# A change to a kernel

A Trainium2 kernel in raw Bass. Each change is traced through the code before it is run; then its result is given, and at the end why.

## The inputs

From the reference program:

~~~python
kernel_name = 'mk_decoder_postln_d1_seqx_r8_9dc3cb'
~~~

The reference program's inputs, by name, type and shape:

~~~text
x: float32 [4, 256, 256]
ctx_1024: float32 [4, 256, 128]
L0_attn_Wq: float32 [256, 256]
L0_attn_Wk: float32 [256, 256]
L0_attn_Wv: float32 [256, 256]
L0_attn_Wo: float32 [256, 256]
L0_xattn_in_proj_w: float32 [256, 128]
L0_xattn_conv_w: float32 [256, 4]
L0_xattn_conv_b: float32 [256]
L0_xattn_x_proj_w: float32 [40, 256]
L0_xattn_dt_proj_w: float32 [256, 8]
L0_xattn_dt_proj_b: float32 [256]
L0_xattn_A_log: float32 [256, 16]
L0_xattn_D: float32 [256]
L0_ffn_w_router: float32 [256, 8]
L0_ffn_w_gate: float32 [8, 256, 512]
L0_ffn_w_up: float32 [8, 256, 512]
L0_ffn_w_down: float32 [8, 512, 256]
~~~

## The kernel

This version passes the check below. Parts that the changes do not touch are left out, as marked.

~~~python
from contextlib import ExitStack
import concourse.bass as bass
from concourse import mybir
F32 = mybir.dt.float32
F32R = mybir.dt.float32r
BF16 = mybir.dt.bfloat16
U32 = mybir.dt.uint32
I32 = mybir.dt.int32
ALU = mybir.AluOpType
ACT = mybir.ActivationFunctionType
AX_X = mybir.AxisListType.X
P = 128
LN_EPS = 1e-5
MASKED = -1e38
GATE_MULT = 0.5
DOWN_MULT = 0.25
BANK = 512
class Chain:
    def __init__(self, engine, semaphore):
        self.engine, self.semaphore, self.base, self.n = engine, semaphore, 0, 0
    def at(self, base):
        self.base, self.n = base, 0
    def link(self, ins):
        self.n += 1
        ins.then_inc(self.semaphore, 1)
        self.engine.wait_ge(self.semaphore, self.base + self.n)
def carve(tensor, at, *shape):
    n = 1
    for s in shape:
        n *= s
    view = tensor[:, at:at + n]
    if len(shape) > 1:
        names = "abcde"[: len(shape)]
        view = view.rearrange(f"p ({' '.join(names)}) -> p {' '.join(names)}", **dict(zip(names, shape)))
    return view, at + n
# ... lines 36 to 56 left out
):
    B, S, HID = x.shape
    DM = ctx_in.shape[2]
    DI, DC = conv_w.shape
    DS = A_log.shape[1]
    DR = dt_proj_w.shape[1]
    NE, _, INTER = w_gate.shape
    HEADS = 16
    HD = HID // HEADS
    QC = S // P
    FC = HID // P
    NT = B * QC
    T = B * S
    HALVES = DI // P
    IC = INTER // P
    SCORE = P + S
    SCALE = float(HD) ** -0.5
    BC = 2 * DS
    NP = DS // 2
    STEPS = B * NP
    TH = T // BANK
    BH = B // TH
    GROUPS = 4
    GH = HEADS // GROUPS
    TOPK = 2
    PICKS = TOPK * NT
    SLOTS = TOPK * T // P + NE - 1
    EXPERT = 3 * FC * INTER
    EARLY = 5
    SPARE = SLOTS * P
    DA, ST, CR, PR = 3, 5, 4, 8
    assert DM == P and DI == S == HID and QC == FC == HALVES == 2 and HD == 16 and BC == 32 and TH == 2
    with ExitStack() as stack:
        def sb(name, shape, dt=F32):
            return stack.enter_context(nc.sbuf_tensor(name, shape, dt))
        def sem(name):
            return stack.enter_context(nc.semaphore(name))
        def wide(view):
            return view.rearrange("p (o n) -> p o n", o=1)
        x2_rows = nc.dram_tensor("x2_rows", [T, HID], F32)
        z_out = nc.dram_tensor("z_out", [SPARE + TOPK * T, HID], F32)
        c_dram = nc.dram_tensor("c_dram", [DS, T], F32)
# ... lines 99 to 104 left out
        exponent = sb("exponent", [P, QC])
# ... lines 106 to 124 left out
        x_in = sb("x_in", [P, 2, QC, HID])
        x1 = sb("x1", [P, 2, QC, HID])
        gx = sb("gx", [P, 2, QC, HID])
        y_sb = sb("y_sb", [P, 2, HALVES, S])
        x_sb = sb("x_sb", [P, NT, HID])
        x2T = sb("x2T", [P, FC, S])
        stats = sb("stats", [P, QC, 6])
        mv = sb("mv", [P, 2, QC, 2])
        rstd = sb("rstd", [P, 2, QC])
        logits = sb("logits", [P, NT, NE])
        top_idx = sb("top_idx", [P, NT, 8], U32)
        slot_expert = sb("slot_expert", [P, SLOTS], I32)
        row_out = sb("row_out", [P, SLOTS], U32)
        row_in = sb("row_in", [P, SLOTS], U32)
        q_m = sb("q_m", [P, 2, FC, S])
        k_sb = sb("k_sb", [P, FC, S])
# ... lines 141 to 149 left out
        def gate_up_of(e, i):
            return experts[:, e, i * FC * INTER:(i + 1) * FC * INTER].rearrange("p o (k n) -> p (o k) n", k=FC)
        def down_of(e):
            return experts[:, e, 2 * FC * INTER:].rearrange("p o (k n) -> p (o k) n", k=IC)
# ... lines 154 to 181 left out
        XG, YG = 3, 3
# ... lines 183 to 221 left out
        psS = stack.enter_context(nc.psum_tensor("psS", [P, 4, BANK], F32))
        psD = stack.enter_context(nc.psum_tensor("psD", [P, 2, BANK], F32))
        psB, psY = psD[:, 0, :], psD[:, 1, :]
        psT = stack.enter_context(nc.psum_tensor("psT", [P, BANK], F32))
        psO = stack.enter_context(nc.psum_tensor("psO", [P, BANK], F32))
        def halves(view):
            return view.rearrange("p (h s) -> p h s", h=HALVES)
        def y_bank(s):
            return (psO if s % 2 else psY)[:, 0:HID]
        def pick(r):
            return rows32_b[:, r:r + 1].broadcast_to([3 * BC, P])
        def two(bank):
            return bank.rearrange("p (k n) -> p k n", k=2)
        def head_of(G, r):
            g = G % GROUPS
            return 8 * (g // 2) + 2 * r + g % 2
# ... lines 238 to 278 left out
        def _(sp):
# ... lines 280 to 291 left out
            def load_x(b):
                if b >= 2:
                    sp.wait_ge(res_rdy, b - 1)
                sp.dma_start(x_in[:, b % 2], x[b].rearrange("(q p) d -> p q d", p=P)).then_inc(ld_x[b % 2], 16)
# ... lines 296 to 303 left out
            def load_c(g):
                b, m = divmod(g, NP)
                if g >= CR:
                    sp.wait_ge(hC_rdy, g - CR + 1)
                rows = c_dram[2 * m:2 * m + 2, b * S:(b + 1) * S].rearrange("(o n) s -> o n s", o=1)
                sp.dma_start(c_rows[:, g % CR], rows.broadcast_to([P, 2, S])).then_inc(ld_c[g % CR], 16)
            def load_expert(e):
                for i, w in enumerate((w_gate, w_up)):
                    sp.dma_start(gate_up_of(slice(e, e + 1), i),
                                 w[e].rearrange("(k p) n -> p k n", p=P)).then_inc(ld_expert, 16)
                sp.dma_start(down_of(slice(e, e + 1)),
                             w_down[e].rearrange("(k p) n -> p k n", p=P)).then_inc(ld_expert, 16)
            def keep_x2(b):
                sp.wait_ge(x2_rdy, b + 1)
                sp.dma_start(x2_rows[:].rearrange("(t p) n -> p t n", p=P)[:, 2 * b:2 * b + QC, :],
                             x_sb[:, 2 * b:2 * b + QC, :]).then_inc(x2_kept, 16)
            for g in range(CR):
                load_c(g)
# ... lines 322 to 345 left out
            for t in range(NT):
                sp.wait_ge(final_rdy, t + 1)
                sp.dma_start(
                    out.rearrange("b (q p) d -> p (b q) d", p=P)[:, t, :], x_sb[:, t, :]
# ... lines 350 to 352 left out
        def _(pool):
# ... lines 354 to 372 left out
            def split_bc(th):
                cols = slice(th * BANK, (th + 1) * BANK)
                mid, low = slice(BC, 2 * BC), slice(2 * BC, 3 * BC)
                pool.wait_ge(bc_rest_rdy, th + 1)
                link(pool.tensor_copy(bc_parts[mid, cols], bc_r[mid, cols]))
                link(pool.tensor_copy(bc_parts[low, cols], bc_r[low, cols]))
                pool.tensor_tensor(bc_parts[low, cols], bc_r[low, cols], bc_parts[low, cols],
                                   ALU.subtract).then_inc(bc_rdy, 1)
                pool.wait_ge(bc_rdy, th + 1)
            pool.wait_ge(zeroed, 2 + DA)
            pool.wait_ge(ones_rdy, 1)
            for th in range(TH):
                split_bc(th)
            def inverse_deviation(k, n):
                pool.wait_ge(var_rdy, k + 1)
                pool.tensor_tensor(rstd[:, n], rstd[:, n], exponent[:], ALU.pow).then_inc(rstd_rdy, 1)
            def multiply_c(g):
                pool.wait_ge(ld_c[g % CR], 16 * (g // CR + 1))
                pool.wait_ge(scanned, 2 * g + 2)
                pool.tensor_tensor(states[:, g % ST], states[:, g % ST], c_rows[:, g % CR].rearrange(
                    "p n (o s) -> p n o s", o=1).broadcast_to([P, 2, HALVES, S]), ALU.mult).then_inc(hC_rdy, 1)
                pool.wait_ge(hC_rdy, g + 1)
                pool.tensor_tensor(states[:, g % ST, 0], states[:, g % ST, 0], states[:, g % ST, 1],
                                   ALU.add).then_inc(pair_rdy, 1)
                pool.wait_ge(pair_rdy, g + 1)
                b, m = divmod(g, NP)
                if m == 0:
                    pool.wait_ge(skip_rdy, HALVES * (b + 1))
                else:
                    pool.wait_ge(y_sum, g)
                pool.tensor_tensor(y_sb[:, b % 2], y_sb[:, b % 2], states[:, g % ST, 0], ALU.add).then_inc(y_sum, 1)
            link(pool.memset(exponent[:], -0.5))
            for b in range(B):
                for m in range(NP):
                    if m == 0 and b > 0:
                        inverse_deviation(2 * (b - 1), 0)
                    multiply_c(NP * b + m)
                    if m == 3 and b > 0:
                        inverse_deviation(2 * (b - 1) + 1, 1)
                    elif m == NP - 2 and b == B - 1:
                        inverse_deviation(2 * b, 0)
                    elif m == 1 and b == 0:
                        link(pool.memset(lower[:], 1.0))
                        link(pool.affine_select(out=lower[:], in_=lower[:], compare_op=ALU.is_gt, fill=0.0, base=0,
                                                pattern=[[1, P]], channel_multiplier=-1))
                        link(pool.memset(ones_b[:], 1.0))
                        link(pool.memset(ones8[:], 1.0))
                    elif m == 2 and b == 0:
                        for row, step in ((iota_row, 1), (steps128, P), (iota8, 1)):
                            link(pool.iota(row[:], pattern=[[step, row.shape[1]]], base=0, channel_multiplier=0,
                                           allow_small_or_imprecise_dtypes=True))
                        link(pool.iota(spare_rows[:], pattern=[[P, SLOTS]], base=0, channel_multiplier=1,
                                       allow_small_or_imprecise_dtypes=True))
                        pool.iota(iota_col[:], pattern=[[0, 1]], base=0, channel_multiplier=1,
                                  allow_small_or_imprecise_dtypes=True).then_inc(consts_b, 1)
                        pool.wait_ge(consts_b, 1)
            inverse_deviation(2 * B - 1, 1)
            pool.wait_ge(in_slot_rdy, 1)
            pool.tensor_tensor(marks[:, 1], in_slot, iota_row[:, SLOTS:SLOTS + PICKS].rearrange(
                "p (k o) -> p k o", o=1).broadcast_to([P, PICKS, SLOTS]), ALU.mult).then_inc(marks_pool, 1)
            def gather(s):
                if s >= XG:
                    pool.wait_ge(xgT_ps, s - XG + 1)
                pool.indirect_dma_start(
                    out=x_rows[:, s % XG], out_offset=None, in_=x2_rows[:],
                    in_offset=bass.IndirectOffsetOnAxis(ap=row_in[:, s:s + 1], axis=0)).then_inc(gathered[s % XG], 16)
            def scatter(s):
                pool.wait_ge(y_rdy, s + 1)
                pool.indirect_dma_start(
                    out=z_out[:], out_offset=bass.IndirectOffsetOnAxis(ap=row_out[:, s:s + 1], axis=0),
                    in_=y_rows[:, s % YG], in_offset=None).then_inc(z_stored[s % YG], 16)
            pool.wait_ge(x2_kept, 16 * B)
            pool.wait_ge(rows_rdy, 1)
            for s in range(XG):
                gather(s)
            pool.wait_ge(rows_rdy, 2)
            for s in range(SLOTS):
                if s + XG < SLOTS:
                    gather(s + XG)
                scatter(s)
            for t in range(NT // QC):
                inverse_deviation(2 * B + t, t % 2)
        @block.scalar
        def _(act):
            for th in range(TH):
                act.wait_ge(ctxT_ps, th + 1)
                act.copy(ctxT[:, BH * th:BH * (th + 1), DC - 1:],
                         psS[:, th, :].rearrange("p (b s) -> p b s", b=BH)).then_inc(ctxT_rdy, 1)
            def activate_conv(th, half):
                i = th * HALVES + half
                act.wait_ge(conv_ps, i + 1)
                act.wait_ge(ld_small, 16 * 4)
                act.activation(u_sb[:, BH * th:BH * (th + 1), half, :], psS[:, i, :].rearrange("p (b s) -> p b s", b=BH),
                               ACT.Silu, bias=vec_sb[:, 0, half:half + 1]).then_inc(u_rdy, 1)
            def take_xdbl(th):
                cols = slice(th * BANK, (th + 1) * BANK)
                bank = psO if th else psT
                act.wait_ge(xdbl_ps, th + 1)
                if th == 0:
                    act.wait_ge(zeroed, 2)
                act.copy(dt_lo[0:DR, cols], bank[3 * BC:3 * BC + DR, :]).then_inc(dt_rdy, 1)
                act.wait_ge(bc_rest_rdy, th + 1)
                act.mul(bc_half[0:BC, cols], bank[0:BC, :], 0.5).then_inc(half_rdy, 1)
            def take_wT(i):
                act.wait_ge(wT_ps, i + 1)
                act.copy(wT[:, i], two(psB if i == 1 else psY)).then_inc(wT_rdy, 1)
            def softplus_parts(th):
                for half in range(HALVES):
                    i = th * HALVES + half
                    act.wait_ge(delta_ps, i + 1)
                    act.activation(e_abs[:, th, half], psS[:, i, :], ACT.Abs).then_inc(abs_rdy, 1)
                act.wait_ge(abs_rdy, HALVES * (th + 1))
                act.activation(e_abs[:, th], e_abs[:, th], ACT.Exp, scale=-1.0).then_inc(act_chain, 1)
                act.wait_ge(act_chain, th + 1)
                act.activation(e_one[:, th], e_abs[:, th], ACT.Identity, bias=1.0).then_inc(exp1_rdy, 1)
                act.activation(e_log[:, th], e_abs[:, th], ACT.Ln, bias=1.0).then_inc(log_rdy, 1)
            for half in range(HALVES):
                activate_conv(0, half)
# ... lines 491 to 501 left out
            def skip(b):
                if b >= 2:
                    act.wait_ge(gatedT_ps, b - 1)
                for half in range(HALVES):
                    act.activation(y_sb[:, b % 2, half], u_sb[:, b, half], ACT.Identity,
                                   scale=vec_sb[:, 1, half:half + 1]).then_inc(skip_rdy, 1)
            def decay(g):
                b, m = divmod(g, NP)
                if g >= DA:
                    act.wait_ge(scanned, 2 * (g - DA) + 2)
                else:
                    act.wait_ge(zeroed, 2 + DA)
                for n in range(2):
                    for half in range(HALVES):
                        act.activation(dA[:, g % DA, n, half, 1:], delta[:, b, half, 1:], ACT.Exp,
                                       scale=A_sb[:, half, 2 * m + n:2 * m + n + 1]).then_inc(dA_rdy, 1)
            def take_xT(b):
                act.wait_ge(xT_ps, b + 1)
                act.copy(xT, two(psT[:] if b == 0 else psS[:, 0, :])).then_inc(xT_rdy, 1)
            def take_q(b):
                act.wait_ge(q_ps, b + 1)
                bank = psO[:] if b == 0 else psS[:, 1, :]
                for a in range(2):
                    act.mul(q_m[:, a], two(bank), hmask[:, a:a + 1]).then_inc(q_rdy, 1)
            def take_k(b):
                act.wait_ge(k_ps, b + 1)
                act.copy(k_sb[:], two(psT[:] if b == 0 else psS[:, 2, :])).then_inc(k_rdy, 1)
            def take_v(b):
                act.wait_ge(v_ps, b + 1)
                act.wait_ge(ones_rdy, 1)
                bank = two(psO[:] if b == 0 else psS[:, 3, :])
                for q in range(QC):
                    ins = act.copy(v_sb[:, q, :, 0:HD], bank[:, q].rearrange("p (h d) -> p h d", d=HD))
                ins.then_inc(v_rdy, 1)
            def exponentials(G, r):
                H = GH * G + r
                act.wait_ge(max_rdy, G + 1)
                if G >= 2:
                    act.wait_ge(probT_ps, 3 * (G - 1))
                act.activation(probs_q[:, H % PR, 0:P], psS[:, r, 0:P], ACT.Exp, bias=negmax[:, G % 2, 0, r:r + 1])
                act.activation(probs_q[:, H % PR, P:], psS[:, r, P:SCORE], ACT.Exp,
                               bias=negmax[:, G % 2, 1, r:r + 1]).then_inc(prob_rdy, 1)
            def take_probT(G, j):
                act.wait_ge(probT_ps, 3 * G + j + 1)
                if G > 0:
                    act.wait_ge(pv_ps, G)
                act.copy(probT[:, j], psT[:].rearrange("p (h n) -> p h n", h=GH)).then_inc(psT_taken, 1)
            def take_o(G):
                act.wait_ge(pv_ps, G + 1)
                act.copy(oT_sb[:], psO[:, 0:S]).then_inc(o_rdy, 1)
            def take_oT(b):
                act.wait_ge(oT_ps, b + 1)
                act.copy(hT, two(psT[:])).then_inc(psT_taken, 1)
            def half_tanh(b):
                act.wait_ge(x1_rdy, b + 1)
                act.activation(gx[:, b % 2], x1[:, b % 2], ACT.Tanh, scale=0.5).then_inc(tanh_rdy, 1)
            def take_x2T(b):
                act.wait_ge(x2T_ps, b + 1)
                act.copy(x2T[:], two(psT[:])).then_inc(psT_taken, 1)
            act.wait_ge(du_rdy, 1)
            decay(0)
            decay(1)
            softplus_parts(1)
            take_xT(0)
            act.wait_ge(pick_rdy, 2)
            take_q(0)
# ... lines 568 to 573 left out
            for b in range(B):
                f = b - 1
                for m in range(NP):
# ... lines 577 to 581 left out
                    G = GROUPS * b + m
                    for r in range(GH):
                        if 1 <= m <= 4 and r < 3:
                            take_probT(G - 1, r)
                        if m < GROUPS:
                            exponentials(G, r)
                    if 1 <= m <= 4:
                        take_o(G - 1)
                    if m == 0 and f >= 0:
                        half_tanh(f)
                    elif m == 4 and b + 1 < B:
                        take_xT(b + 1)
                        if b >= 1:
                            skip(b + 1)
                    elif m == 5 and f >= 0:
                        take_x2T(f)
                    elif m == 6:
                        if b + 1 < B:
                            take_q(b + 1)
                        take_oT(b)
                    elif m == 7 and b + 1 < B:
                        take_k(b + 1)
                        take_v(b + 1)
            half_tanh(B - 1)
            take_x2T(B - 1)
            act.wait_ge(shifted, 1)
            act.activation(probs[:], probs[:], ACT.Exp).then_inc(lexp_rdy, 1)
            act.wait_ge(in_slot_rdy, 1)
            act.activation(marks[:, 0], in_slot, ACT.Identity, scale=iota_col[:]).then_inc(marks_act, 1)
            def take_rows(s):
                act.wait_ge(xgT_ps, s + 1)
                if s >= 2:
                    act.wait_ge(up_ps, s - 1)
                act.copy(xgT[:, s % 2], psT[:, 0:FC * P].rearrange("p (k n) -> p k n", k=FC)).then_inc(xgT_rdy, 1)
            def gate(s):
                act.wait_ge(gate_ps, s + 1)
                if s >= 2:
                    act.wait_ge(h_rdy, s - 1)
                act.activation(silu_g[:, s % 2], psS[:, s % 2, :], ACT.Silu, scale=GATE_MULT).then_inc(silu_rdy, 1)
            def take_y(s):
                act.wait_ge(down_ps, s + 1)
                if s >= YG:
                    act.wait_ge(z_stored[s % YG], 16 * (s // YG))
                act.copy(y_rows[:, s % YG], y_bank(s)).then_inc(y_rdy, 1)
            take_rows(0)
            for s in range(SLOTS):
                gate(s)
                if s + 1 < SLOTS:
                    take_rows(s + 1)
                if s > 0:
                    take_y(s - 1)
            take_y(SLOTS - 1)
        @block.vector
        def _(dve):
            chain = Chain(dve, dve_chain)
            link = chain.link
            dve.wait_ge(consts, 1)
            dve.wait_ge(ld_win, 32)
            for k in range(DC):
                for h in range(HALVES):
                    ins = dve.tensor_scalar(win_k[:, k, h], win_raw[:, h], convw_sb[:, h, k:k + 1], None, ALU.mult)
            ins.then_inc(wk_rdy, 1)
            link(dve.tensor_tensor(rows32[:], ident[0:3 * BC, 0:BC], ident[0:3 * BC, BC:2 * BC], ALU.add))
# ... lines 645 to 647 left out
            link(dve.tensor_reduce(hmask[:], hsum[:].rearrange("p (g a) -> p a g", a=2), AX_X, ALU.add))
            dve.tensor_scalar(hmask[:], hmask[:], SCALE, None, ALU.mult).then_inc(pick_rdy, 1)
            for i in range(2):
                dve.wait_ge(winT_ps, i + 1)
# ... lines 652 to 659 left out
            dve.wait_ge(ld_small, 16 * 4)
            dve.tensor_scalar(vec_sb[:, 1, :], vec_sb[:, 1, :], 0.5, None, ALU.mult).then_inc(D_rdy, 1)
            def take_bc(th):
                cols = slice(th * BANK, (th + 1) * BANK)
                bank = (psO if th else psT)[0:3 * BC, :]
                dve.wait_ge(xdbl_ps, th + 1)
                dve.tensor_copy(bc_parts[:, cols], bank).then_inc(bc_hi_rdy, 1)
                dve.wait_ge(bc_hi_rdy, th + 1)
                dve.tensor_tensor(bc_r[0:3 * BC, cols], bank, bc_parts[:, cols], ALU.subtract).then_inc(bc_rest_rdy, 1)
            def steps(th):
                b = slice(BH * th, BH * (th + 1))
# ... lines 671 to 682 left out
                link(ins)
                dve.tensor_tensor(du[:, b], delta[:, b], u_sb[:, b], ALU.mult).then_inc(du_rdy, 1)
            take_bc(0)
            take_bc(1)
# ... lines 687 to 690 left out
            def multiply_b(g):
                b, m = divmod(g, NP)
                if m == 0 and b % BH == 0:
                    dve.wait_ge(du_rdy, b // BH + 1)
                for n in range(2):
                    dve.wait_ge(b_ps, 2 * g + n + 1)
                    dve.tensor_tensor(halves(psD[:, n, :]), du[:, b], halves(psD[:, n, :]), ALU.mult).then_inc(b_used, 1)
            def scan(g):
                if g >= ST:
                    dve.wait_ge(y_sum, g - ST + 1)
                for n in range(2):
                    dve.wait_ge(b_used, 2 * g + n + 1)
                    dve.wait_ge(dA_rdy, 4 * g + 2 * n + 2)
                    dve.tensor_tensor_scan(
                        states[:, g % ST, n].rearrange("p h s -> p (h s)"), dA[:, g % DA, n].rearrange("p h s -> p (h s)"),
                        psD[:, n, :], 0.0, ALU.mult, ALU.add).then_inc(scanned, 1)
            def maxima(G):
                dve.wait_ge(score_ps, G + 1)
                dve.tensor_reduce(negmax[:, G % 2, 0], psS[:, :, 0:P], AX_X, ALU.max, negate=True)
                dve.tensor_reduce(negmax[:, G % 2, 1], psS[:, :, P:SCORE], AX_X, ALU.max, negate=True).then_inc(max_rdy, 1)
            def normalise(G):
                t, a = divmod(G % GROUPS, 2)
                dve.wait_ge(oback_ps, G + 1)
                back = psO[:, S:].rearrange("p (q r d) -> p q r d", q=QC, d=BC)
                link(dve.reciprocal(recip[:], back[:, :, :, HD]))
                dve.tensor_tensor(
                    o_sb[:, :, t * P:(t + 1) * P].rearrange("p q (r a d) -> p q r a d", a=2, d=HD)[:, :, :, a],
                    back[:, :, :, 0:HD], recip[:].rearrange("p q (r o) -> p q r o", o=1).broadcast_to([P, QC, GH, HD]),
                    ALU.mult).then_inc(norm_rdy, 1)
            def norm_stats(src, n=0):
                for q in range(QC):
                    dve.bn_stats(stats[:, q], src(q))
                dve.drain()
                for q in range(QC):
                    ins = dve.bn_aggr(mv[:, n, q], stats[:, q])
                link(ins)
                dve.tensor_scalar(rstd[:, n], mv[:, n, :, 1], LN_EPS, None, ALU.add).then_inc(var_rdy, 1)
            def norm_apply(k, src, n=0):
                dve.wait_ge(rstd_rdy, k + 1)
                for q in range(QC):
                    ins = dve.tensor_scalar(src(q), src(q), mv[:, n, q, 0:1], rstd[:, n, q:q + 1], ALU.subtract, ALU.mult)
                return ins
            def x1_of(b):
                return lambda q: x1[:, b % 2, q]
            def tiles(t):
                return lambda q: x_sb[:, 2 * t + q]
            def residual(b):
                dve.wait_ge(attn_ps, b + 1)
                dve.tensor_tensor(x1[:, b % 2], two(psS[:, 0, :]), x_in[:, b % 2], ALU.add).then_inc(res_rdy, 1)
                dve.wait_ge(res_rdy, b + 1)
                norm_stats(x1_of(b), 0)
            def gating(b):
                dve.wait_ge(tanh_rdy, b + 1)
                link(dve.scalar_tensor_tensor(out=gx[:, b % 2], in0=gx[:, b % 2], scalar=1.0, in1=x1[:, b % 2],
                                              op0=ALU.add, op1=ALU.mult))
            def gate_output(b):
                dve.wait_ge(y_sum, NP * (b + 1))
                dve.tensor_tensor(y_sb[:, b % 2], y_sb[:, b % 2], gx[:, b % 2], ALU.mult).then_inc(gated_rdy, 1)
            def add_gated(b):
                dve.wait_ge(gatedT_ps, b + 1)
                dve.tensor_tensor(x_sb[:, 2 * b:2 * b + 2], two(psT[:]), x1[:, b % 2], ALU.add).then_inc(psT_taken, 1)
                dve.wait_ge(psT_taken, taken["gated", b])
                norm_stats(tiles(b), 1)
            def take_logits(b):
                dve.wait_ge(logit_ps, b + 1)
                dve.tensor_copy(logits[:, 2 * b:2 * b + QC, :],
                                psT[:, 0:QC * NE].rearrange("p (t e) -> p t e", t=QC)).then_inc(psT_taken, 1)
            for b in range(B):
                f = b - 1
                for m in range(NP):
# ... lines 761 to 763 left out
                    if g == 0:
                        steps(1)
                    if m == 3 and f >= 0:
                        add_gated(f)
                    if m < GROUPS:
                        maxima(GROUPS * b + m)
                    if 2 <= m <= 5:
                        normalise(GROUPS * b + m - 2)
                    if m == 0 and f >= 0:
                        norm_apply(2 * f, x1_of(f), 0).then_inc(x1_rdy, 1)
                    elif m == 1 and f >= 0:
                        gating(f)
                        gate_output(f)
                    elif m == 4 and f >= 0:
                        norm_apply(2 * f + 1, tiles(f), 1).then_inc(x2_rdy, 1)
                    elif m == 6:
                        if f >= 0:
                            take_logits(f)
                        if b == B - 1:
                            residual(b)
                    elif m == 7:
                        if b < B - 1:
                            residual(b)
                        else:
                            norm_apply(2 * b, x1_of(b), 0).then_inc(x1_rdy, 1)
                            gating(b)
            gate_output(B - 1)
            add_gated(B - 1)
            norm_apply(2 * B - 1, tiles(B - 1), 1).then_inc(x2_rdy, 1)
            take_logits(B - 1)
            def per_expert(view):
                return view.rearrange("p (t o) -> p t o", o=1).broadcast_to([P, NT, NE])
            def router():
                dve.wait_ge(psT_taken, taken["logit", B - 1])
                link(dve.tensor_reduce(small[:, 0, :], logits[:], AX_X, ALU.max))
                dve.tensor_tensor(probs[:], logits[:], per_expert(small[:, 0, :]), ALU.subtract).then_inc(shifted, 1)
                dve.wait_ge(lexp_rdy, 1)
                dve.wait_ge(consts_b, 1)
# ... lines 802 to 816 left out
                dve.memset(picks_b[:, NT], 0.0)
                dve.tensor_tensor(picks_b[:, 0:NT], picked[:, 0], picked[:, 1], ALU.add).then_inc(picks_rdy, 1)
            def place_rows():
                dve.wait_ge(rank_ps, 1)
# ... lines 821 to 849 left out
                link(dve.tensor_reduce(slot_e, reached, AX_X, ALU.add))
                dve.tensor_scalar(slot_expert[:], slot_e, float(NE - 1), None, ALU.min).then_inc(slots_rdy, 1)
                dve.wait_ge(rows_ps, 1)
                found = psY[:, 0:2 * SLOTS].rearrange("p (l s) -> p l s", l=2)
# ... lines 854 to 857 left out
                link(dve.tensor_tensor(plane, plane, row_f, ALU.add))
                dve.tensor_scalar(row_in[:], plane, -float(SPARE), 0.0, ALU.add, ALU.max).then_inc(rows_rdy, 1)
                dve.tensor_tensor(row_out[:], row_f, spare_rows[:], ALU.max).then_inc(rows_rdy, 1)
            def take_hidden(s):
                dve.wait_ge(hgT_ps, s + 1)
                if s >= 2:
                    dve.wait_ge(down_ps, s - 1)
                dve.tensor_copy(hgT[:, s % 2], psB.rearrange("p (c n) -> p c n", c=IC)).then_inc(hgT_rdy, 1)
            def hidden(s):
                dve.wait_ge(silu_rdy, s + 1)
                dve.wait_ge(up_ps, s + 1)
                if s >= 2:
                    dve.wait_ge(hgT_ps, s - 1)
                dve.tensor_tensor(h_f[:, s % 2], silu_g[:, s % 2], psS[:, 2 + s % 2, :], ALU.mult).then_inc(h_rdy, 1)
            router()
            place_rows()
# ... lines 874 to 878 left out
            def combine(t):
                dve.wait_ge(ld_z[t], 32)
                for i in range(TOPK):
                    for q in range(QC):
                        at = 2 * t + q
                        ins = dve.scalar_tensor_tensor(out=x_sb[:, at], in0=z_rows[i][:, at], scalar=top_val[:, at, i:i + 1],
                                                       in1=x_sb[:, at], op0=ALU.mult, op1=ALU.add)
                    link(ins)
                norm_stats(tiles(t), t % 2)
            def final_apply(t):
                norm_apply(2 * B + t, tiles(t), t % 2).then_inc(final_rdy, 2)
            combine(0)
            for t in range(1, NT // QC):
                combine(t)
                final_apply(t - 1)
            final_apply(NT // QC - 1)
        @block.tensor
        def _(pe):
            pe.wait_ge(consts, 1)
            pe.wait_ge(ld_ctx, 16)
            for i in range(TH):
                for j in range(4):
# ... lines 901 to 914 left out
            def convolve(th, half):
                if th == 0 and half == 0:
                    pe.wait_ge(ctxT_rdy, 2)
                    pe.wait_ge(winT_rdy, 2)
                    pe.wait_ge(zeroed, 1)
                for k in range(DC):
                    ins = pe.matmul(psS[:, th * HALVES + half, :], winT[:, k, half * P:(half + 1) * P],
                                    ctxT[:, BH * th:BH * (th + 1), k:k + S], start=(k == 0), stop=(k == DC - 1))
                ins.then_inc(conv_ps, 1)
            def transpose_w(i):
                if i >= 2:
                    pe.wait_ge(wT_rdy, 2 * i - 3)
                bank = psB if i == 1 else psY
                for k in range(FC):
                    for c in range(FC):
                        ins = pe.transpose(bank[:, k * HID + c * P:k * HID + (c + 1) * P], w_raw[:, i, c, k * P:(k + 1) * P],
                                           ident[:])
                ins.then_inc(wT_ps, 1)
            def project_u(th):
                pe.wait_ge(u_rdy, HALVES * (th + 1))
                pe.wait_ge(ssmT_rdy, 1)
                bank = psO if th else psT
                for half in range(HALVES):
                    ins = pe.matmul(bank[0:3 * BC + DR, :], xpT[:, half, :], u_sb[:, BH * th:BH * (th + 1), half, :],
                                    start=(half == 0), stop=(half == HALVES - 1))
                ins.then_inc(xdbl_ps, 1)
            def project_dt(th):
                pe.wait_ge(dt_rdy, th + 1)
                for half in range(HALVES):
                    pe.matmul(psS[:, th * HALVES + half, :], dtwT[0:DR + 1, half * P:(half + 1) * P],
                              dt_lo[0:DR + 1, th * BANK:(th + 1) * BANK], start=True, stop=True).then_inc(delta_ps, 1)
# ... lines 946 to 958 left out
            def transpose_x(b):
                pe.wait_ge(ld_x[b % 2], 16 * (b // 2 + 1))
                bank = psT[:] if b == 0 else psS[:, 0, :]
                for q in range(QC):
                    for k in range(FC):
                        ins = pe.transpose(bank[:, k * S + q * P:k * S + (q + 1) * P],
                                           x_in[:, b % 2, q, k * P:(k + 1) * P], ident[:])
                ins.then_inc(xT_ps, 1)
            def project_qk(b, i, c, bank, done):
                if c == 0:
                    pe.wait_ge(xT_rdy, b + 1)
                for k in range(FC):
                    ins = pe.matmul(bank[:, c * S:(c + 1) * S], wT[:, i, k, c * P:(c + 1) * P], xT[:, k, :],
                                    start=(k == 0), stop=(k == FC - 1))
                if c == FC - 1:
                    ins.then_inc(done, 1)
            def project_v(b, q, bank):
                for k in range(FC):
                    ins = pe.matmul(bank[:, q * HID:(q + 1) * HID], xT[:, k, q * P:(q + 1) * P], wT[:, 2, k, :],
                                    start=(k == 0), stop=(k == FC - 1))
                if q == QC - 1:
                    ins.then_inc(v_ps, 1)
            def broadcast_b(g, n):
                b, m = divmod(g, NP)
                if g == BH * NP:
                    pe.wait_ge(bc_rdy, 2)
                if g > 0:
                    pe.wait_ge(scanned, 2 * (g - 1) + n + 1)
                pe.matmul(halves(psD[:, n, :]), pick(2 * m + n), wide(bc_parts[:, b * S:(b + 1) * S]).broadcast_to(
                    [3 * BC, HALVES, S]), start=True, stop=True).then_inc(b_ps, 1)
# ... lines 989 to 1014 left out
            def take_turn(use):
                if taken[use] > 1:
                    pe.wait_ge(psT_taken, taken[use] - 1)
            def transpose_probs(G, j):
                if j == 0:
                    pe.wait_ge(prob_rdy, GH * (G + 1))
                take_turn(("prob", 3 * G + j))
                for r in range(GH):
                    ins = pe.transpose(psT[:, r * P:(r + 1) * P], probs_q[:, (GH * G + r) % PR, j * P:(j + 1) * P], ident[:])
                ins.then_inc(probT_ps, 1)
            def weigh_values(G):
                if G > 0:
                    pe.wait_ge(norm_rdy, G)
                for k in range(QC):
                    pe.wait_ge(psT_taken, taken["prob", 3 * G + 1 + k])
                    for r in range(GH):
                        out_ps = psO[32 * r:32 * r + BC, k * P:S].rearrange("p (j n) -> p j n", n=P)
                        ins = pe.matmul(out_ps, v_sb[:, k, head_of(G, r), :], probT[:, 2 * k:2 + k, r, :], start=(k == 0),
                                        stop=True, skip_group_check=True)
                ins.then_inc(pv_ps, 1)
            def turn_back(G):
                pe.wait_ge(o_rdy, G + 1)
                for q in range(QC):
                    ins = pe.transpose(psO[:, S + q * P:S + (q + 1) * P], oT_sb[:, q * P:(q + 1) * P], ident[:])
                ins.then_inc(oback_ps, 1)
            def transpose_o(b):
                pe.wait_ge(norm_rdy, GROUPS * (b + 1))
                take_turn(("oT", b))
                for t in range(FC):
                    for q in range(QC):
                        ins = pe.transpose(psT[:, t * S + q * P:t * S + (q + 1) * P], o_sb[:, q, t * P:(t + 1) * P], ident[:])
                ins.then_inc(oT_ps, 1)
            def project_out(b):
                pe.wait_ge(psT_taken, taken["oT", b])
                if b + 1 < B:
                    pe.wait_ge(xT_rdy, b + 2)
                else:
                    pe.wait_ge(prob_rdy, GROUPS * GH * B)
                for q in range(QC):
                    for k in range(FC):
                        ins = pe.matmul(psS[:, 0, q * HID:(q + 1) * HID], hT[:, k, q * P:(q + 1) * P], wT[:, 3, k, :],
                                        start=(k == 0), stop=(k == FC - 1))
                ins.then_inc(attn_ps, 1)
            def transpose_gated(b):
                pe.wait_ge(gated_rdy, b + 1)
                take_turn(("gated", b))
                for q in range(QC):
                    for k in range(HALVES):
                        ins = pe.transpose(psT[:, q * HID + k * P:q * HID + (k + 1) * P],
                                           y_sb[:, b % 2, k, q * P:(q + 1) * P], ident[:])
                ins.then_inc(gatedT_ps, 1)
            def transpose_x2(b):
                pe.wait_ge(x2_rdy, b + 1)
                take_turn(("x2T", b))
                for q in range(QC):
                    for k in range(FC):
                        ins = pe.transpose(psT[:, k * S + q * P:k * S + (q + 1) * P],
                                           x_sb[:, 2 * b + q, k * P:(k + 1) * P], ident[:])
                ins.then_inc(x2T_ps, 1)
            def route(b):
                take_turn(("logit", b))
                for q in range(QC):
                    for k in range(FC):
                        ins = pe.matmul(psT[:, q * NE:(q + 1) * NE], x2T[:, k, q * P:(q + 1) * P], wr_sb[:, k, :],
                                        start=(k == 0), stop=(k == FC - 1))
                ins.then_inc(logit_ps, 1)
# ... lines 1081 to 1096 left out
            for b in range(B):
                f = b - 1
                for m in range(NP):
                    g = NP * b + m
                    G = GROUPS * b + m
# ... lines 1102 to 1152 left out
            def rank_picks():
                pe.wait_ge(picks_rdy, 1)
                out_ps = psB[:, 0:(NT + 1) * NE].rearrange("p (t e) -> p t e", e=NE)
                pe.matmul(out_ps, lower[:], picks_b, start=True, stop=True)
                for t in range(NT):
                    ins = pe.matmul(out_ps[:, t + 1:], ones_b[:], picks_b[:, t:t + 1].broadcast_to([P, NT - t, NE]),
                                    start=False, stop=True, skip_group_check=True)
                ins.then_inc(rank_ps, 1)
            def invert_places():
                pe.wait_ge(marks_act, 1)
                pe.wait_ge(marks_pool, 1)
                for k in range(PICKS):
                    if k % 4 == 0:
                        pe.wait_ge(in_tile_rdy, k // 4 + 1)
                    ins = pe.matmul(psY[:, 0:2 * SLOTS], in_tile[:, k], marks[:, :, k], start=(k == 0),
                                    stop=(k == PICKS - 1))
                ins.then_inc(rows_ps, 1)
            def expert_of(s):
                return pe.value_load(slot_expert[0:1, s:s + 1], min_val=0, max_val=NE - 1)
            def transpose_rows(s):
                pe.wait_ge(gathered[s % XG], 16 * (s // XG + 1))
                if s > 0:
                    pe.wait_ge(xgT_rdy, s)
                for k in range(FC):
                    ins = pe.transpose(psT[:, k * P:(k + 1) * P], x_rows[:, s % XG, k * P:(k + 1) * P], ident[:])
                ins.then_inc(xgT_ps, 1)
            def project(s, e, i, bank, done):
                for k in range(FC):
                    ins = pe.matmul(psS[:, bank, :], xgT[:, s % 2, k, :], gate_up_of(bass.ds(e, 1), i)[:, k, :],
                                    start=(k == 0), stop=(k == FC - 1))
                ins.then_inc(done, 1)
            def transpose_hidden(s):
                pe.wait_ge(h_rdy, s + 1)
                if s > 0:
                    pe.wait_ge(hgT_rdy, s)
                for c in range(IC):
                    ins = pe.transpose(psB[:, c * P:(c + 1) * P], h_f[:, s % 2, c * P:(c + 1) * P], ident[:])
                ins.then_inc(hgT_ps, 1)
            def down(s, e):
                pe.wait_ge(hgT_rdy, s + 1)
                if s >= 2:
                    pe.wait_ge(y_rdy, s - 1)
                for c in range(IC):
                    ins = pe.matmul(y_bank(s), hgT[:, s % 2, c, :], down_of(bass.ds(e, 1))[:, c, :], start=(c == 0),
                                    stop=(c == IC - 1))
                ins.then_inc(down_ps, 1)
# ... lines 1199 to 1220 left out
_INS = ['x', 'ctx_1024', 'L0_attn_Wq', 'L0_attn_Wk', 'L0_attn_Wv', 'L0_attn_Wo', 'L0_xattn_in_proj_w',
        'L0_xattn_conv_w', 'L0_xattn_conv_b', 'L0_xattn_x_proj_w', 'L0_xattn_dt_proj_w', 'L0_xattn_dt_proj_b',
        'L0_xattn_A_log', 'L0_xattn_D', 'L0_ffn_w_router', 'L0_ffn_w_gate', 'L0_ffn_w_up', 'L0_ffn_w_down']
_OUTS = [((4, 256, 256), 'float32')]
def kernel(**inputs):
# ... lines 1226 to 1231 left out
    for name in _INS:
        a = _np.ascontiguousarray(inputs[name])
        arrays[f"in_{name}_dram"] = a
        args.append(nc.dram_tensor(f"in_{name}_dram", a.shape, _mybir.dt.from_np(a.dtype), kind="ExternalInput").ap())
    for i, (shape, dtype) in enumerate(_OUTS):
        dt = _mybir.dt.from_np(_np.dtype(dtype))
        args.append(nc.dram_tensor(f"out_{i}_dram", shape, dt, kind="ExternalOutput").ap())
# ... lines 1239 to 1243 left out
~~~

## The check

Each version is built for the chip and then run in the instruction-level simulator with its race detector on. The run must end, and the outputs must be finite and agree with the reference within bounds. A version can fail by a data race, a semaphore race, a deadlock, NaN or inf, wrong values, a read of memory that it has not written, or a refusal by the build. The simulator fills memory that was never written with NaN and refuses most reads of bytes that still belong to an earlier tile.

## Change 1, to the kernel above

~~~diff
--- before.py
+++ after.py
@@ -131,6 +131,7 @@
         stats = sb("stats", [P, QC, 6])
         mv = sb("mv", [P, 2, QC, 2])
         rstd = sb("rstd", [P, 2, QC])
+        shift = sb("shift", [P, 2, QC])
         logits = sb("logits", [P, NT, NE])
         top_idx = sb("top_idx", [P, NT, 8], U32)
         slot_expert = sb("slot_expert", [P, SLOTS], I32)
@@ -383,9 +384,14 @@
             pool.wait_ge(ones_rdy, 1)
             for th in range(TH):
                 split_bc(th)
-            def inverse_deviation(k, n):
+            def inverse_deviation(k, n, done, count):
+                if count > 0:
+                    pool.wait_ge(done, count)
                 pool.wait_ge(var_rdy, k + 1)
-                pool.tensor_tensor(rstd[:, n], rstd[:, n], exponent[:], ALU.pow).then_inc(rstd_rdy, 1)
+                pool.tensor_scalar(shift[:, n], mv[:, n, :, 0], -1.0, None, ALU.mult)
+                link(pool.tensor_scalar(rstd[:, n], mv[:, n, :, 1], LN_EPS, None, ALU.add))
+                link(pool.tensor_tensor(rstd[:, n], rstd[:, n], exponent[:], ALU.pow))
+                pool.tensor_tensor(shift[:, n], shift[:, n], rstd[:, n], ALU.mult).then_inc(rstd_rdy, 1)
             def multiply_c(g):
                 pool.wait_ge(ld_c[g % CR], 16 * (g // CR + 1))
                 pool.wait_ge(scanned, 2 * g + 2)
@@ -405,12 +411,12 @@
             for b in range(B):
                 for m in range(NP):
                     if m == 0 and b > 0:
-                        inverse_deviation(2 * (b - 1), 0)
+                        inverse_deviation(2 * (b - 1), 0, x1_rdy, b - 1)
                     multiply_c(NP * b + m)
                     if m == 3 and b > 0:
-                        inverse_deviation(2 * (b - 1) + 1, 1)
+                        inverse_deviation(2 * (b - 1) + 1, 1, x2_rdy, b - 1)
                     elif m == NP - 2 and b == B - 1:
-                        inverse_deviation(2 * b, 0)
+                        inverse_deviation(2 * b, 0, x1_rdy, b)
                     elif m == 1 and b == 0:
                         link(pool.memset(lower[:], 1.0))
                         link(pool.affine_select(out=lower[:], in_=lower[:], compare_op=ALU.is_gt, fill=0.0, base=0,
@@ -426,7 +432,7 @@
                         pool.iota(iota_col[:], pattern=[[0, 1]], base=0, channel_multiplier=1,
                                   allow_small_or_imprecise_dtypes=True).then_inc(consts_b, 1)
                         pool.wait_ge(consts_b, 1)
-            inverse_deviation(2 * B - 1, 1)
+            inverse_deviation(2 * B - 1, 1, x2_rdy, B - 1)
             pool.wait_ge(in_slot_rdy, 1)
             pool.tensor_tensor(marks[:, 1], in_slot, iota_row[:, SLOTS:SLOTS + PICKS].rearrange(
                 "p (k o) -> p k o", o=1).broadcast_to([P, PICKS, SLOTS]), ALU.mult).then_inc(marks_pool, 1)
@@ -451,7 +457,10 @@
                     gather(s + XG)
                 scatter(s)
             for t in range(NT // QC):
-                inverse_deviation(2 * B + t, t % 2)
+                if t < 2:
+                    inverse_deviation(2 * B + t, t, x2_rdy, B)
+                else:
+                    inverse_deviation(2 * B + t, t % 2, final_rdy, 2 * (t - 1))
         @block.scalar
         def _(act):
             for th in range(TH):
@@ -552,6 +561,15 @@
             def take_oT(b):
                 act.wait_ge(oT_ps, b + 1)
                 act.copy(hT, two(psT[:])).then_inc(psT_taken, 1)
+            def normalise_rows(k, src, n, done, count):
+                act.wait_ge(rstd_rdy, k + 1)
+                for q in range(QC):
+                    ins = act.activation(src(q), src(q), ACT.Identity, bias=shift[:, n, q:q + 1], scale=rstd[:, n, q:q + 1])
+                ins.then_inc(done, count)
+            def x1_of(b):
+                return lambda q: x1[:, b % 2, q]
+            def tiles(t):
+                return lambda q: x_sb[:, 2 * t + q]
             def half_tanh(b):
                 act.wait_ge(x1_rdy, b + 1)
                 act.activation(gx[:, b % 2], x1[:, b % 2], ACT.Tanh, scale=0.5).then_inc(tanh_rdy, 1)
@@ -588,10 +606,14 @@
                     if 1 <= m <= 4:
                         take_o(G - 1)
                     if m == 0 and f >= 0:
+                        normalise_rows(2 * f, x1_of(f), 0, x1_rdy, 1)
                         half_tanh(f)
-                    elif m == 4 and b + 1 < B:
-                        take_xT(b + 1)
-                        if b >= 1:
+                    elif m == 4:
+                        if f >= 0:
+                            normalise_rows(2 * f + 1, tiles(f), 1, x2_rdy, 1)
+                        if b + 1 < B:
+                            take_xT(b + 1)
+                        if 1 <= b < B - 1:
                             skip(b + 1)
                     elif m == 5 and f >= 0:
                         take_x2T(f)
@@ -602,7 +624,9 @@
                     elif m == 7 and b + 1 < B:
                         take_k(b + 1)
                         take_v(b + 1)
+            normalise_rows(2 * (B - 1), x1_of(B - 1), 0, x1_rdy, 1)
             half_tanh(B - 1)
+            normalise_rows(2 * B - 1, tiles(B - 1), 1, x2_rdy, 1)
             take_x2T(B - 1)
             act.wait_ge(shifted, 1)
             act.activation(probs[:], probs[:], ACT.Exp).then_inc(lexp_rdy, 1)
@@ -631,6 +655,8 @@
                 if s > 0:
                     take_y(s - 1)
             take_y(SLOTS - 1)
+            for t in range(NT // QC):
+                normalise_rows(2 * B + t, tiles(t), t % 2, final_rdy, 2)
         @block.vector
         def _(dve):
             chain = Chain(dve, dve_chain)
@@ -717,19 +743,15 @@
                     o_sb[:, :, t * P:(t + 1) * P].rearrange("p q (r a d) -> p q r a d", a=2, d=HD)[:, :, :, a],
                     back[:, :, :, 0:HD], recip[:].rearrange("p q (r o) -> p q r o", o=1).broadcast_to([P, QC, GH, HD]),
                     ALU.mult).then_inc(norm_rdy, 1)
-            def norm_stats(src, n=0):
+            def norm_stats(k, src, n=0):
+                if k >= 2:
+                    dve.wait_ge(rstd_rdy, k - 1)
                 for q in range(QC):
                     dve.bn_stats(stats[:, q], src(q))
                 dve.drain()
                 for q in range(QC):
                     ins = dve.bn_aggr(mv[:, n, q], stats[:, q])
-                link(ins)
-                dve.tensor_scalar(rstd[:, n], mv[:, n, :, 1], LN_EPS, None, ALU.add).then_inc(var_rdy, 1)
-            def norm_apply(k, src, n=0):
-                dve.wait_ge(rstd_rdy, k + 1)
-                for q in range(QC):
-                    ins = dve.tensor_scalar(src(q), src(q), mv[:, n, q, 0:1], rstd[:, n, q:q + 1], ALU.subtract, ALU.mult)
-                return ins
+                ins.then_inc(var_rdy, 1)
             def x1_of(b):
                 return lambda q: x1[:, b % 2, q]
             def tiles(t):
@@ -738,7 +760,7 @@
                 dve.wait_ge(attn_ps, b + 1)
                 dve.tensor_tensor(x1[:, b % 2], two(psS[:, 0, :]), x_in[:, b % 2], ALU.add).then_inc(res_rdy, 1)
                 dve.wait_ge(res_rdy, b + 1)
-                norm_stats(x1_of(b), 0)
+                norm_stats(2 * b, x1_of(b), 0)
             def gating(b):
                 dve.wait_ge(tanh_rdy, b + 1)
                 link(dve.scalar_tensor_tensor(out=gx[:, b % 2], in0=gx[:, b % 2], scalar=1.0, in1=x1[:, b % 2],
@@ -750,7 +772,7 @@
                 dve.wait_ge(gatedT_ps, b + 1)
                 dve.tensor_tensor(x_sb[:, 2 * b:2 * b + 2], two(psT[:]), x1[:, b % 2], ALU.add).then_inc(psT_taken, 1)
                 dve.wait_ge(psT_taken, taken["gated", b])
-                norm_stats(tiles(b), 1)
+                norm_stats(2 * b + 1, tiles(b), 1)
             def take_logits(b):
                 dve.wait_ge(logit_ps, b + 1)
                 dve.tensor_copy(logits[:, 2 * b:2 * b + QC, :],
@@ -769,13 +791,9 @@
                         maxima(GROUPS * b + m)
                     if 2 <= m <= 5:
                         normalise(GROUPS * b + m - 2)
-                    if m == 0 and f >= 0:
-                        norm_apply(2 * f, x1_of(f), 0).then_inc(x1_rdy, 1)
-                    elif m == 1 and f >= 0:
+                    if m == 1 and f >= 0:
                         gating(f)
                         gate_output(f)
-                    elif m == 4 and f >= 0:
-                        norm_apply(2 * f + 1, tiles(f), 1).then_inc(x2_rdy, 1)
                     elif m == 6:
                         if f >= 0:
                             take_logits(f)
@@ -785,11 +803,9 @@
                         if b < B - 1:
                             residual(b)
                         else:
-                            norm_apply(2 * b, x1_of(b), 0).then_inc(x1_rdy, 1)
                             gating(b)
             gate_output(B - 1)
             add_gated(B - 1)
-            norm_apply(2 * B - 1, tiles(B - 1), 1).then_inc(x2_rdy, 1)
             take_logits(B - 1)
             def per_expert(view):
                 return view.rearrange("p (t o) -> p t o", o=1).broadcast_to([P, NT, NE])
@@ -884,14 +900,9 @@
                         ins = dve.scalar_tensor_tensor(out=x_sb[:, at], in0=z_rows[i][:, at], scalar=top_val[:, at, i:i + 1],
                                                        in1=x_sb[:, at], op0=ALU.mult, op1=ALU.add)
                     link(ins)
-                norm_stats(tiles(t), t % 2)
-            def final_apply(t):
-                norm_apply(2 * B + t, tiles(t), t % 2).then_inc(final_rdy, 2)
-            combine(0)
-            for t in range(1, NT // QC):
+                norm_stats(2 * B + t, tiles(t), t % 2)
+            for t in range(NT // QC):
                 combine(t)
-                final_apply(t - 1)
-            final_apply(NT // QC - 1)
         @block.tensor
         def _(pe):
             pe.wait_ge(consts, 1)
~~~

### Trace

1. The diff, hunk by hunk.
- `shift` is a new SBUF tensor, [P, 2, QC] F32, 16 bytes per partition.
- Pool `inverse_deviation` gains `done, count`. It reads `mv`, writes `shift` and `rstd`, and increments `rstd_rdy` on its last instruction.
- The Pool call sites pass `x1_rdy`, `x2_rdy` or `final_rdy` with counts.
- ACT gains `normalise_rows`, in place on `x1` or `x_sb`, called at m == 0, at m == 4, after the loop and after `take_y(SLOTS - 1)`. The m == 4 branch is regrouped.
- DVE `norm_stats` takes k, waits on `rstd_rdy` for k >= 2, and increments `var_rdy` on the last `bn_aggr`. `norm_apply` and `final_apply` go.

2. Does the order of k agree on all three engines? B = 4, NP = 8, NT // QC = 4. Pool calls k = 0, 1 in b = 1; 2, 3 in b = 2; 4, 5, 6 in b = 3; then 7; then 8 to 11. DVE runs k = 0 at b = 0, m = 7; 1 at b = 1, m = 3; and so on, with 6 at b = 3, m = 6, then 7, then 8 to 11. ACT runs the same sequence. `rstd_rdy` and `var_rdy` each have one printed incrementing engine, so value k + 1 names exactly call k.

3. Is `shift` written before Pool multiplies it? The first `tensor_scalar` has no link. The next two instructions are linked, and the Pool waits for both. The Trainium skill warns that consecutive Pool instructions do not synchronise different cores. Here each core reads only its own 16 partitions, and starts an instruction after finishing its share of the previous one. Completion of the second instruction needs all eight cores, so every core has finished the first. The `link` waits therefore also cover `shift`. `rstd` goes add, link, pow, link, multiply, so each read has a wait in front.

4. Is `mv` safe in both directions? `ins.then_inc(var_rdy, 1)` sits on the q = 1 `bn_aggr`; q = 0 is earlier on the strict-FIFO DVE queue. Pool waits `var_rdy, k + 1` before reading. For overwriting, `dve.wait_ge(rstd_rdy, k - 1)` means call k - 2, the previous user of plane n, has finished. At k = 2 the value is 1, so call 0 is done; at k = 11 the value is 10, so call 9 is done. The plane is k % 2 throughout.

The lost `link` after `bn_aggr` leaves `stats` to be checked. The next `bn_stats` always follows a DVE wait on a later DVE instruction: `res_rdy` in `residual`, `psT_taken` in `add_gated`, or the link in `combine`. That closes the reuse of `stats`.

5. Can Pool overwrite `rstd` or `shift` while ACT still reads them? The previous reader of plane n is `normalise_rows(k - 2)`.
- k = 2f waits `x1_rdy >= f`, which call 2(f - 1) supplies. For f = 0 there is no reader and the wait is skipped. For k = 6 the passed count is b = 3.
- k = 2f + 1 waits `x2_rdy >= f`. For k = 7 the count is 3, supplied by call 5.
- k = 8 reuses the plane of k = 6 and waits `x2_rdy >= 4`; ACT runs call 7 after call 6 and `half_tanh`, and its queue is strict FIFO. k = 9 also waits 4.
- k = 10 waits `final_rdy >= 2`, from call 8; k = 11 waits 4, from call 9.

All counts hold.

6. Does ACT's in-place write collide with DVE on `x1`? DVE `bn_stats` reads precede `var_rdy`, then Pool, then `rstd_rdy, k + 1`, then ACT. `half_tanh` waits `x1_rdy, b + 1`, and `gating` waits `tanh_rdy, b + 1`, so DVE's later reads in `gating` and `add_gated` are after the write.

Did the old DVE increment of `x1_rdy` protect `gx`? `half_tanh(f)` overwrites the plane last read by `gate_output(f - 2)`, at m = 1 of iteration f - 1. ACT now gets there through `var_rdy` of `residual(f)`, at m = 7 of iteration f, or m = 6 for f = 3. That is later on DVE, so `gx` is covered.

7. `x_sb`: PE `transpose_x2` and SP `keep_x2` wait `x2_rdy, b + 1`, which now follows both ACT activations. `combine` reads values written by ACT without a direct wait. `take_logits(B - 1)` waits `logit_ps`; PE's `route` follows the `x2T` turn (its exact order is partly left out), which ACT takes after call 7. `combine` also waits `ld_z[t]`, and Pool's gathers wait `x2_kept, 16 * B`. The last stage goes `combine`, `var_rdy`, `rstd_rdy`, ACT, `final_rdy`. SP waits t + 1 up to 8, and four increments of 2 reach 8; values 2 per pair cover tiles 2t and 2t + 1.

8. Deadlock, m = 0, b = 1: ACT needs `rstd_rdy >= 1`. Pool runs call 0 before `multiply_c(8)` and needs `var_rdy >= 1`, from `residual(0)` at m = 7 of b = 0. ACT's preceding `exponentials(4, r)` already needs DVE's later `maxima(4)`. DVE first needs ACT's tanh at m = 1.

m = 4, b = 1: ACT needs call 1, which Pool issues after `multiply_c(11)`. That needs `scanned >= 24` and `add_gated(0)`, which DVE runs at m = 3 before `maxima(7)`; ACT has consumed that maximum already. `norm_stats(1)` does not wait on `rstd_rdy`. The ACT `decay` calls in the loop are left out, so their lead is not visible; DVE formerly waited here for the same Pool result.

End: call 6 comes after `multiply_c(30)`. `norm_stats(6)` needs `rstd_rdy >= 5`, given at b = 3, m = 0. ACT passes m = 7 with nothing printed to wait for, runs call 6 and tanh, and DVE's `gating(3)` proceeds. Then `norm_stats(7)` needs 6 (call 5), Pool call 7 needs `var_rdy >= 8`, and ACT follows. In the tail, `norm_stats(10)` needs 9, from call 8, which needs only `var_rdy >= 9`. No cycle appears.

9. Are the operands legal and the values right? Pool touches only SBUF. The Trainium skill gives ACTIVATE as `func(scale * in + bias)`, with [128,1] pointer operands for both. With `shift` = -mean * rstd, the result is x * rstd - mean * rstd, the old formula up to rounding. `bn_aggr` writes mean at index 0 and variance at 1, as the removed lines used them. The regrouped m == 4 branch keeps `skip(b + 1)` for b = 1, 2 only, as before.

10. Nothing found fails. The riskiest access is Pool's rewrite of `shift` and `rstd` while ACT may still be reading the plane, closed by `pool.wait_ge(done, count)`. What stays open is the left-out ACT and PE ordering. The forecast is that the check passes.

Verdict before the run: it passes the check (chance of passing: 87 in 100).

### Result

The version passed the check.

## Why change 1 passed

A near version failed with a data race:

~~~text
RaceCondition: Single-core race (core 0)
WRITE(mv) without proper synchronization with prior op READ(mv) which is Pool instruction #209, but this WRITE is only synchronized with Pool instructions through #162.
Prior Instruction I-762 :  PL TensorScalarPtr wait:S[var_rdy]>=9 out=[dt.float32@shift_set:[[4, 128], [1, 2]]] in=[dt.float32@mv_set:[[8, 128], [2, 2]], -1] op0=AluOpType.mult reverse0=False op1=AluOpType.bypass reverse1=False apply_transpose=False is_tensor_scalar_addr=False is_scalar_tensor_tensor=False is_tensor_tensor_scan=False negate_second_output=False 
[cut]
~~~

From that version to this one (the hunks that bear on the fault; 4 others are left out):

~~~diff
--- before.py
+++ after.py
@@ -385,5 +385,7 @@
             for th in range(TH):
                 split_bc(th)
-            def inverse_deviation(k, n):
+            def inverse_deviation(k, n, done, count):
+                if count > 0:
+                    pool.wait_ge(done, count)
                 pool.wait_ge(var_rdy, k + 1)
                 pool.tensor_scalar(shift[:, n], mv[:, n, :, 0], -1.0, None, ALU.mult)
@@ -456,5 +458,8 @@
                 scatter(s)
             for t in range(NT // QC):
-                inverse_deviation(2 * B + t, t % 2)
+                if t < 2:
+                    inverse_deviation(2 * B + t, t, x2_rdy, B)
+                else:
+                    inverse_deviation(2 * B + t, t % 2, final_rdy, 2 * (t - 1))
         @block.scalar
         def _(act):
@@ -739,5 +744,7 @@
                     back[:, :, :, 0:HD], recip[:].rearrange("p q (r o) -> p q r o", o=1).broadcast_to([P, QC, GH, HD]),
                     ALU.mult).then_inc(norm_rdy, 1)
-            def norm_stats(src, n=0):
+            def norm_stats(k, src, n=0):
+                if k >= 2:
+                    dve.wait_ge(rstd_rdy, k - 1)
                 for q in range(QC):
                     dve.bn_stats(stats[:, q], src(q))
@@ -894,5 +901,5 @@
                                                        in1=x_sb[:, at], op0=ALU.mult, op1=ALU.add)
                     link(ins)
-                norm_stats(tiles(t), t % 2)
+                norm_stats(2 * B + t, tiles(t), t % 2)
             for t in range(NT // QC):
                 combine(t)
~~~

The easiest break is reuse of a plane of `mv`. Call k uses plane k % 2, so the `bn_aggr` of call 10 overwrites what Pool reads in call 8. `dve.wait_ge(rstd_rdy, k - 1)` closes this: at k = 10 it waits for 9, the increment on call 8's last Pool instruction. That instruction follows two `link` waits, so both `mv` reads are complete.

The near version lacks that wait. Its message names the earlier read: a Pool instruction with `var_rdy` >= 9, so call 8, input `mv`, output `shift`. The writer is likely `bn_aggr` of call 10 in `combine(2)`. DVE was synchronised with Pool only through #162, and the read is #209. Calls 2 to 9 had indirect ordering, through `tanh_rdy` in `gating` and (partly left out) `logit_ps` in `take_logits`. Nothing printed in `combine` orders DVE after call 8.

In the original kernel no Pool instruction read `mv`, and `norm_apply` waited on `rstd_rdy` on DVE. The change moved the read to Pool and the apply to ACT.

Pool's own `pool.wait_ge(done, count)` guards `rstd` and `shift` against ACT's reads; a run without only that wait is not run. The rule, that a rewrite on another engine needs a wait on the reader's completion, comes from the message and from the skill's statement that engines synchronise only through semaphores.

On a chip. No chip run of this version is shown, and a pass in the simulator leaves that open.

The trace in hindsight. Step 4 decided it: the wait value k - 1 covers call k - 2, the plane's previous reader, including k = 10. Step 5 correctly closed the matching ACT-to-Pool hazard on `rstd` and `shift`.

One false statement, in step 8: call 8 "needs only `var_rdy >= 9`". It also passes `pool.wait_ge(done, count)` with `x2_rdy` and count B = 4, as step 5 itself listed. The ACT call 7 supplies that, so no cycle follows.

Step 7's route from `route` to `combine` and step 8's `decay` lead rested partly on left-out lines. The pass settles both for the simulator. Step 10 ranked the Pool rewrite riskiest; the near run reported `mv`.

To carry over. When a statistics buffer's reader moves to another engine, check for each plane's next overwrite that the writer waits on the last reader's completion, especially in a tail loop where a removed apply step had supplied a wait.
